# A change to a kernel

A Trainium2 kernel in raw Bass. Each change is traced through the code before it is run; then its result is given, and at the end why.

## The inputs

From the reference program:

~~~python
kernel_name = 'mk_xattn_ffn_d2_seqx_r4_a936d3'
~~~

The reference program's inputs, by name, type and shape:

~~~text
x: float32 [8, 256, 512]
ctx_2048: float32 [8, 256, 512]
mask_Bx1x2048_fk1: float32 [8, 1, 512]
mask_BxSx4224_bf0: bool [8, 256, 1056]
L0_xattn_Wq: float32 [256, 256]
L0_xattn_bq: float32 [256]
L0_xattn_Wk: float32 [256, 256]
L0_xattn_bk: float32 [256]
L0_xattn_Wv: float32 [256, 256]
L0_xattn_bv: float32 [256]
L0_ffn_weight1: bfloat16 [1408, 512]
L0_ffn_weight2: bfloat16 [1408, 512]
L0_ffn_weight3: bfloat16 [512, 1408]
L1_xattn_wq: float32 [512, 512]
L1_xattn_wk: float32 [512, 512]
L1_xattn_wv: float32 [512, 512]
L1_xattn_wo: float32 [512, 512]
L1_ffn_w1: float32 [1408, 512]
L1_ffn_w2: float32 [1408, 512]
L1_ffn_w3: float32 [512, 1408]
~~~

## The kernel

This version passes the check below. Parts that the changes do not touch are left out, as marked.

~~~python
from contextlib import ExitStack
import concourse.bass as bass
from concourse import mybir
F32 = mybir.dt.float32
BF16 = mybir.dt.bfloat16
FP16 = mybir.dt.float16
ALU = mybir.AluOpType
ACT = mybir.ActivationFunctionType
AX = mybir.AxisListType
P = 128
B = 8
S = 256
D = 512
F = 1408
DK = D // P
SK = S // P
FK = F // P
HEADS = 16
HD = S // HEADS
G = 4
NG = HEADS // G
# ... lines 22 to 34 left out
BLOCKS = F * D // QB
BPP = BLOCKS // P
SP_P = 88
ROUND = 1.5 * 2.0 ** 23
XS = 1024.0
HS = 64.0
def wait(eng, sem, value):
    if isinstance(value, int) and value <= 0:
        return
    eng.wait_ge(sem, value)
# ... lines 45 to 51 left out
    def __init__(self, eng, sem, base=0):
        self.eng, self.sem, self.base, self.n = eng, sem, base, 0
# ... lines 54 to 58 left out
    def sb(name, shape, dt):
        return ctx.enter_context(nc.sbuf_tensor(name, shape, dt))
    def ps(name, shape, dt=F32):
        return ctx.enter_context(nc.psum_tensor(name, shape, dt))
    def sem(name):
        return ctx.enter_context(nc.semaphore(name))
    return sb, ps, sem
def weights_block(nc, keep, dram, A):
    with ExitStack() as ctx:
        sb, ps, sem = make_tools(nc, ctx)
# ... lines 69 to 76 left out
        rep = sb("block_scale", [P, 3, BPP], BF16)
# ... lines 78 to 109 left out
        rep_in = sem("rep_in")
        scaled = sem("scaled")
        wq_done = sem("wq_done")
        turned = sem("turned")
# ... lines 114 to 129 left out
        jobs = []
# ... lines 131 to 138 left out
        with nc.Block() as block:
            @block.sync
            def _(sp):
                sp.dma_start(mk[:], A["mask"].rearrange("b o t -> (b o) t")).then_inc(mask_in, 16)
# ... lines 143 to 149 left out
                sp.dma_start(pk[:], dram["peak"].rearrange("w (p j) -> p w j", p=SP_P)).then_inc(peak_in, 16)
                sp.wait_ge(rep_done, 1)
                sp.dma_start(dram["rep"].rearrange("w (p j) -> p w j", p=SP_P), rp[:]).then_inc(rep_out, 16)
                sp.wait_ge(rep_out, 16)
                for v in range(3):
                    sp.dma_start(rep[:, v, :].rearrange("p (i j) -> p i j", j=width[v] // QB),
                                 blocks_of(dram["rep"], v)).then_inc(rep_in, 16)
                sp.wait_ge(mask_done, 1)
                sp.dma_start(dram["rowq"], rowq[:]).then_inc(mask_out, 16)
                sp.dma_start(dram["rowk"], rowk[:]).then_inc(mask_out, 16)
                sp.wait_ge(mask_out, 32)
            @block.gpsimd
            def _(pool):
                nc.gpsimd.memset(keep["identf"][:], 0.0).then_inc(const_a, 1)
                nc.gpsimd.memset(keep["identb"][:], 0.0).then_inc(const_a, 1)
# ... lines 165 to 170 left out
            def _(act):
# ... lines 172 to 178 left out
                for w in range(3):
                    if w < 2:
                        absolute(w + 1)
                    for n, (v, k, i, m) in enumerate(jobs):
                        if v == w and not on_dve(n):
                            act.wait_ge(turned, n + 1)
# ... lines 185 to 187 left out
            def _(pe):
# ... lines 189 to 199 left out
                for n, (w, k, i, m) in enumerate(jobs):
# ... lines 201 to 210 left out
                    last.then_inc(turned, 1)
            @block.vector
            def _(dve):
# ... lines 214 to 217 left out
                def parts(src, a, b, c):
# ... lines 219 to 231 left out
                for w in range(3):
                    dve.wait_ge(w_in[w], 16)
                    nc.vector.tensor_reduce(peak[:, w, :], wn[w][:].rearrange("p (n e) -> p n e", e=QB), AX.X, ALU.max,
                                            apply_absolute_value=True).then_inc(peak_done, 1)
                def ternary(w):
# ... lines 237 to 241 left out
                    nc.vector.scalar_tensor_tensor(keep["f1"][w][:].rearrange("p k f -> p (k f)"), wf[:],
                                                   thr[:, w:w + 1], tm[:], ALU.is_gt, ALU.subtract).then_inc(tern, 1)
# ... lines 244 to 247 left out
                nc.vector.tensor_reduce(psum_[:], pk[:], AX.X, ALU.add).then_inc(sum_done, 1)
# ... lines 249 to 265 left out
                for w in range(3):
                    by = rpeak[:, w, :].unsqueeze(2).broadcast_to([P, BPP, QB])
                    nc.vector.tensor_tensor(sc[:].rearrange("p (n e) -> p n e", e=QB),
                                            wn[w][:].rearrange("p (n e) -> p n e", e=QB), by, ALU.mult).then_inc(scaled, 1)
# ... lines 270 to 275 left out
                    if w:
                        dve.wait_ge(turned, first_of(w))
# ... lines 278 to 282 left out
                    dve.wait_ge(rep_in, 48)
                    by = rep[:, w, :].unsqueeze(2).broadcast_to([P, BPP, QB])
                    nc.vector.tensor_tensor(lo[:].rearrange("p (n e) -> p n e", e=QB),
                                            up[:].rearrange("p (n e) -> p n e", e=QB), by, ALU.mult).then_inc(wq_done, 1)
                    if w < 2:
                        ternary(w + 1)
                    for n, (v, k, i, m) in enumerate(jobs):
                        if v == w and on_dve(n):
                            dve.wait_ge(turned, n + 1)
                            nc.vector.tensor_copy(keep["f0"][w][:, k, P * i:P * (i + m)],
                                                  pt[n % 2][:, 0:P * m]).then_inc(turned_dve, 1)
                dve.wait_ge(turned_dve, sum(map(on_dve, range(len(jobs)))))
def head_attention_block(nc, keep, dram, A):
    with ExitStack() as ctx:
        sb, ps, sem = make_tools(nc, ctx)
# ... lines 298 to 303 left out
        bv = sb("bv", [P, S], F32)
# ... lines 305 to 312 left out
        tgt = sb("tgt", [P, SK, D], F32)
        st = sb("st", [P, SK, 6], F32)
# ... lines 315 to 322 stand in the diff
        Qs = sb("Qs", [STACK, NG, G, D], BF16)
        Ks = sb("Ks", [STACK, NG, G, D], BF16)
        prob = sb("prob", [P, DK, G, D], F32)
        vst = sb("vst", [P, DK, S], F32)
        vt = sb("vt", [P, 2, DK, G, 32], F32)
        nmx = sb("nmx", [P, 2, G, DK], F32)
        nmr = sb("nmr", [P, G, DK], F32)
        nmp = sb("nmp", [P, 3, G, DK], BF16)
        nrow = [sb(f"nrow{i}", [3 * G, D], BF16) for i in range(2)]
        U = sb("U", [P, D], F32)
        rs = sb("rs", [P, DK, G], F32)
        O = sb("O", [P, DK, S], F32)
        pB = [ps(f"pB{i}", [P, D]) for i in range(2)]
        pA = [ps(f"pA{i}", [P, D]) for i in range(4)]
# ... lines 337 to 343 stand in the diff
        filled = [sem(f"filled{i}") for i in range(NG)]
        maxrow = [sem(f"maxrow{i}") for i in range(NG)]
        x_t = A["x"].rearrange("b (k p) d -> b p k d", p=P)
# ... lines 347 to 353 stand in the diff
            (0, 0): [("q", 0, 1), ("k", 0, 1)], (0, 1): [("t", 3, -1)], (0, 2): [("nm", 1, 0)],
            (0, 3): [("o", 0, -1), ("o", 1, -1)],
# ... lines 356 to 360 left out
        def emptied(job, b):
            kind, i, ahead = job
            n = b + ahead
            if kind in "qk":
                return s["q_act"], 4 * n + 2 * i + (kind == "k") + 1
            if kind == "v":
                return s["v_dve"], 2 * n + i + 1
# ... lines 368 to 381 left out
        def a_unit(eng_wait, g_of, half, unit):
            return 8 * half + unit
        block = ctx.enter_context(nc.Block())
        def over_sequences(eng, body):
# ... lines 386 to 388 left out
            body(B - 2, False, False, True)
            body(B - 1, False, True, True)
        @block.sync
        def _(sp):
            for t, src in ((wq, "a0wqt"), (wk, "a0wkt"), (wv, "a0wvt")):
                sp.dma_start(t[:], A[src].rearrange("(k p) o -> p k o", p=P)).then_inc(s["w_in"], 16)
            for t, src in ((bq, "a0bq"), (bk, "a0bk")):
                sp.dma_start(t[:], A[src].rearrange("(k p) -> p k", p=P),
                             allow_slow_non_contiguous=True).then_inc(s["w_in"], 16)
            sp.dma_start(bv[:], A["a0bv"].partition_broadcast(P)).then_inc(s["w_in"], 16)
            def load_x(b):
                wait(sp, s["ln_done"], 2 * b)
                sp.dma_start(xin[:], x_t[b]).then_inc(s["x_in"], 16)
# ... lines 402 to 410 stand in the diff
            def store_parts(b, ot):
                for n, to in enumerate((dram["q"], dram["k"])):
                    sp.wait_ge(s["q_pool"], 4 * b + 2 * ot + n + 1)
                    sp.dma_start(to[b, :, P * ot:P * (ot + 1), :].rearrange("r p t -> p r t"),
                                 qp[n][:]).then_inc(q_out[n], 16)
            def fill(b, g):
                wait(sp, s["b_pe"], 64 * b + 16 * (g + 1) - 64)
# ... lines 418 to 421 left out
                for m in (3, 2, 1):
                    rows = slice(HD * r, HD * (r + m))
                    of = slice(4 * HD * g, 4 * HD * (g + 1))
                    part = dram["q"][b, Q_PART[r], of, :].rearrange("(d h) t -> d (h t)", d=HD)
                    parts = dram["k"][b, 0:m, of, :].rearrange("r (d h) t -> r d (h t)", d=HD)
                    sp.dma_start(Qs[rows, g, :, :].rearrange("p h t -> p (h t)"),
                                 part.unsqueeze(0).broadcast_to([m, HD, G * D])).then_inc(filled[g], 16)
                    sp.dma_start(Ks[rows, g, :, :].rearrange("p h t -> p (h t)"), parts).then_inc(filled[g], 16)
                    r += m
                rq, rk = dram["rowq"][b], dram["rowk"][b]
                sp.dma_start(Qs[MASK_ROW:MAX_ROW, g, :, :],
                             rq.unsqueeze(1).broadcast_to([MASK_ROWS, G, D])).then_inc(filled[g], 16)
                sp.dma_start(Ks[MASK_ROW:STACK, g, :, :],
                             rk.unsqueeze(1).broadcast_to([MASK_ROWS + 3, G, D])).then_inc(filled[g], 16)
# ... lines 436 to 443 stand in the diff
                fill(0, 2 * ot + 1)
            load_ctx(1)
            load_mrow(1)
            def body(b, first, last, ending):
                if not first:
                    wait(sp, s["out_done"], 2 * b - 1)
                    sp.dma_start(xres[:], x_t[b - 1]).then_inc(s["xr_in"], 16)
                if not ending:
                    load_x(b + 2)
                if not last:
# ... lines 454 to 462 stand in the diff
                    store_parts(b + 1, 1)
# ... lines 464 to 471 stand in the diff
                if not last:
                    fill(b + 1, 3)
            over_sequences(sp, body)
            sp.dma_start(xres[:], x_t[B - 1]).then_inc(s["xr_in"], 16)
            sp.wait_ge(s["out_done"], 2 * B + 1)
            sp.dma_start(x1_t[B - 1], xout[:]).then_inc(s["out_store"], 16)
            sp.wait_ge(s["out_store"], 16 * B + 16)
        @block.tensor
        def _(pe):
            def misc(job, b, first, last):
                kind, i, ahead = job
                n = b + ahead
                prev, at = before(job, b, first, last)
                wait(pe, *emptied(prev, at))
                run(kind, i, n)
            def run(kind, i, n):
                if kind in "qk":
# ... lines 489 to 496 left out
                    x.then_inc(s["q_pe"], 1)
                elif kind == "v":
# ... lines 499 to 503 left out
                    x.then_inc(s["v_pe"], 1)
# ... lines 505 to 516 left out
                else:
                    pe.wait_ge(s["t_done"], 4 * n + 4)
# ... lines 519 to 522 left out
            def row_scores(b, g, u):
                if u == 0:
                    pe.wait_ge(filled[g], FILL * (b + 1))
                wait(pe, s["max_done"], 64 * b + 16 * g + u - 3)
                j, tt = u // 4, u % 4
                nc.tensor.matmul(pA[tt][:], Qs[0:MAX_ROW, g, j, P * tt:P * (tt + 1)], Ks[0:MAX_ROW, g, j, :],
                                 start=True, stop=True).then_inc(s["a_pe"], 1)
            def column_scores(b, g, c, j):
                if c == 0 and j == 0:
                    pe.wait_ge(maxrow[g], 16 * (b + 1))
                wait(pe, s["exp_done"], 64 * b + 16 * g + 4 * c + j - 1)
                nc.tensor.matmul(pB[j % 2][:], Ks[:, g, j, P * c:P * (c + 1)], Qs[:, g, j, :],
                                 start=True, stop=True).then_inc(s["b_pe"], 1)
            def values(b, g, c):
                pe.wait_ge(s["exp_done"], 64 * b + 16 * g + 4 * c + 4)
                if c == 0:
                    wait(pe, s["av_act"], 4 * b + g)
                    pe.wait_ge(s["vt_ready"], 4 * b + g + 1)
                for j in range(G):
                    x = nc.tensor.matmul(pV[32 * j:32 * (j + 1), :], vt[:, g % 2, c, j, :], prob[:, c, j, :],
                                         start=(c == 0), stop=(c == DK - 1))
                x.then_inc(s["av_pe"], 1)
            pe.wait_ge(s["w_in"], 96)
            prev = None
            for job in PROLOGUE[:-1]:
                if prev:
                    wait(pe, *emptied(prev, 0))
                run(job[0], job[1], 0)
                prev = job
            for u in range(16):
                row_scores(0, 0, u)
            wait(pe, *emptied(prev, 0))
            run("nm", 0, 0)
            for u in range(8):
                row_scores(0, 1, u)
            def body(b, first, last, ending):
                for g in range(NG):
                    for c in range(DK):
                        ahead = g + 1 if c < 2 else g + 2
# ... lines 562 to 583 stand in the diff
            run("t", 3, B - 1)
            wait(pe, *emptied(("t", 3, 0), B - 1))
            run("o", 0, B - 1)
            wait(pe, *emptied(("o", 0, 0), B - 1))
# ... lines 588 to 595 stand in the diff
                    wait(act, s["q_pool"], 4 * b + 2 * i + n - 1)
                    nc.scalar.activation(qf[n][:], pM[:], ACT.Identity, bias=(bq4 if n == 0 else bk)[:, i:i + 1],
                                         scale=0.25 if n == 0 else 1.0).then_inc(s["q_act"], 1)
            def nm_evac(b, g):
                act.wait_ge(s["nm_pe"], 4 * b + g + 1)
                if g >= 2:
                    act.wait_ge(maxrow[g - 2], 16 * (b + 1))
                else:
                    wait(act, maxrow[g + 2], 16 * b)
# ... lines 605 to 612 stand in the diff
                    nc.scalar.activation(prob[:, c, j, :], pB[j % 2][:], ACT.Exp).then_inc(s["exp_done"], 1)
            def av_evac(b, g):
                act.wait_ge(s["av_pe"], 16 * b + 4 * g + 4)
                wait(act, s["t_pe"], 4 * b + g)
                nc.scalar.activation(U[:], pV[:], ACT.Copy).then_inc(s["av_act"], 1)
            q_evac(0, 0)
            q_evac(0, 1)
            nm_evac(0, 0)
# ... lines 621 to 639 stand in the diff
        def _(pool):
            carry = Carrier(nc.gpsimd, pjunk)
            nc.gpsimd.memset(halfpow[:], -0.5)
            nc.gpsimd.memset(pjunk[:], 0.0).then_inc(s["const_ln"], 1)
            nc.gpsimd.memset(vt[:], 0.0).then_inc(s["vt_zero"], 1)
            pool.wait_ge(s["vt_zero"], 1)
# ... lines 646 to 651 stand in the diff
                nc.gpsimd.tensor_tensor(rstd[:], mv[:, :, 1], halfpow[:], ALU.pow).then_inc(s["ln_rstd"], 1)
            def split(b, i, which=(0, 1)):
                for n in which:
                    e = 4 * b + 2 * i + n
                    base = 4 * e
                    pool.wait_ge(s["q_act"], e + 1)
                    if i == 0 and n == 0:
                        pool.wait_ge(s["mrow_in"], 16 * (b + 1))
                    wait(pool, q_out[n], 16 * (2 * b + i))
                    wait(pool, s["q_pool"], e)
                    nc.gpsimd.tensor_tensor(qf[n][:], qf[n][:], mrow[:], ALU.mult).then_inc(s["mrow_read"], 1)
                    pool.wait_ge(s["mrow_read"], e + 1)
                    carry()
                    nc.gpsimd.tensor_scalar(qp[n][:, 0, :], qf[n][:], 1.0, 0.0, ALU.mult, ALU.add).then_inc(s["plch"], 1)
                    pool.wait_ge(s["plch"], 3 * e + 1)
                    nc.gpsimd.tensor_tensor(qr[:], qf[n][:], qp[n][:, 0, :], ALU.subtract).then_inc(s["plch"], 1)
                    pool.wait_ge(s["plch"], 3 * e + 2)
                    carry()
                    nc.gpsimd.tensor_scalar(qp[n][:, 1, :], qr[:], 1.0, 0.0, ALU.mult, ALU.add).then_inc(s["plch"], 1)
                    pool.wait_ge(s["plch"], 3 * e + 3)
                    nc.gpsimd.tensor_tensor(qp[n][:, 2, :], qr[:], qp[n][:, 1, :], ALU.subtract).then_inc(s["q_pool"], 1)
            def max_parts(b, g):
                e = 4 * b + g
                src = nmx[:, g % 2, :, :]
                pool.wait_ge(s["max_done"], 16 * (e + 1))
                wait(pool, s["nm_pe"], e)
                wait(pool, s["nmp_done"], e)
                carry()
                nc.gpsimd.tensor_scalar(nmp[:, 0], src, 1.0, 0.0, ALU.mult, ALU.add).then_inc(s["nm_a"], 1)
                pool.wait_ge(s["nm_a"], 3 * e + 1)
                nc.gpsimd.tensor_tensor(nmr[:], src, nmp[:, 0], ALU.subtract).then_inc(s["nm_a"], 1)
                pool.wait_ge(s["nm_a"], 3 * e + 2)
                carry()
                nc.gpsimd.tensor_scalar(nmp[:, 1], nmr[:], 1.0, 0.0, ALU.mult, ALU.add).then_inc(s["nm_a"], 1)
                pool.wait_ge(s["nm_a"], 3 * e + 3)
# ... lines 687 to 694 stand in the diff
                    x = nc.gpsimd.tensor_scalar(vt[:, g % 2, c, :, 0:HD],
                                                vst[:, c, 4 * HD * g:4 * HD * (g + 1)].rearrange("p (j d) -> p j d", d=HD),
                                                msrc[:, c:c + 1], 1.0, ALU.mult, ALU.mult)
                    x.then_inc(s["vt_ready"] if c == DK - 1 else s["vcopy"], 1)
# ... lines 699 to 704 left out
            def body(b, first, last, ending):
                for g in range(NG):
# ... lines 707 to 720 left out
        def _(dve):
# ... lines 722 to 731 left out
            def ln_apply(b):
                dve.wait_ge(s["ln_rstd"], b + 1)
                wait(dve, s["q_pe"], 4 * b - 1)
                for k in range(SK):
                    nc.vector.tensor_scalar(tgt[:, k, :], xin[:, k, :], mv[:, k, 0:1], rstd[:, k:k + 1],
                                            ALU.subtract, ALU.mult).then_inc(s["ln_done"], 1)
            def maxima(b, g, u0, n):
                for u in range(u0, u0 + n):
                    dve.wait_ge(s["a_pe"], 64 * b + 16 * g + u + 1)
                    if u == 0:
                        wait(dve, s["nmp_done"], 4 * b + g - 1)
                    nc.vector.tensor_reduce(nmx[:, g % 2, u // 4, u % 4:u % 4 + 1], pA[u % 4][:], AX.X, ALU.max,
                                            negate=True).then_inc(s["max_done"], 1)
            def v_evac(b, i):
                dve.wait_ge(s["v_pe"], 2 * b + i + 1)
                if i == 0:
                    wait(dve, s["vt_ready"], 4 * b)
                for k in range(2):
                    x = nc.vector.tensor_tensor(vst[:, 2 * i + k, :], pM[:, S * k:S * (k + 1)], bv[:], ALU.add)
                    x.then_inc(s["v_dve"] if k else s["dch"], 1)
# ... lines 752 to 763 stand in the diff
                    wait(dve, s["o_pe"], 2 * b)
# ... lines 765 to 774 stand in the diff
            carry = Carrier(nc.vector, vjunk)
            step0 = Chain(dve, s["dch"])
            step0(nc.vector.memset(vjunk[:], 0.0))
            nc.vector.memset(start_junk[:, 0:1], 0.0).then_inc(s["out_done"], 1)
            nc.vector.memset(start_junk[:, 1:2], 0.0).then_inc(s["out_store"], 16)
            nc.vector.tensor_scalar(bq4[:], bq[:], 0.25, None, ALU.mult).then_inc(s["bias"], 1)
            ln_stats(0)
            ln_apply(0)
            v_evac(0, 0)
            v_evac(0, 1)
            ln_stats(1)
            ln_apply(1)
            maxima(0, 0, 0, 16)
            maxima(0, 1, 0, 8)
            def body(b, first, last, ending):
                for g in range(NG):
# ... lines 791 to 812 stand in the diff
def dense_block(nc, keep, dram, A, out):
    with ExitStack() as ctx:
        sb, ps, sem = make_tools(nc, ctx)
# ... lines 816 to 823 left out
        xh = sb("xh", [P, DK, S], FP16)
        xl = sb("xl", [P, DK, S], FP16)
        xt = sb("xt", [P, DK, S], F32)
# ... lines 827 to 839 stand in the diff
        v = [sb(f"v{h}", [P, SK, D], F32) for h in range(2)]
        cn = [sb(f"cn{h}", [P, SK, D], F32) for h in range(2)]
        ct = [sb(f"ct{h}", [P, DK, S], F32) for h in range(2)]
        pr = [sb(f"pr{h}", [P, SK, D], F32) for h in range(2)]
        pT = sb("pT", [P, DK, S], F32)
        oT = sb("oT", [P, DK, S], F32)
# ... lines 846 to 849 left out
        bank = [ps(f"double{i}", [P, 2, D]) for i in range(4)]
# ... lines 851 to 857 left out
        dve_did = sem("dve_did")
        ln_var = sem("ln_var2")
        ln_rstd = sem("ln_rstd2")
# ... lines 861 to 872 stand in the diff
        JOBS = (ups(0, 0) + [("turn", 0, 1, 0), ("down", 0, 0, 0)] + ups(0, 1)
                + [("turn", 1, 0, 0), ("down", 0, 1, 0), ("k", 1, 0, 0), ("q", 1, 0, 0), ("v", 1, 0, 0), ("turn", 1, 1, 0),
# ... lines 875 to 908 left out
        def over_pairs(eng, body):
            body(0)
            with eng.Fori(1, B // 2) as it:
                body(it)
        x_src = dram["x1"].rearrange("b (k p) d -> b p k d", p=P)
        o_dst = out.rearrange("b (k p) d -> b p k d", p=P)
        c_src = A["ctx"].rearrange("b (k p) d -> b p k d", p=P)
        ct_src = A["ctxt"].rearrange("b (k p) t -> b p k t", p=P)
# ... lines 917 to 923 stand in the diff
                sp.dma_start(wat[n][:], A[f"a1w{n}t"].rearrange("(k p) e -> p k e", p=P)).then_inc(w_in, 16)
            def contexts(it, h):
                sp.dma_start(cn[h][:], c_src[2 * it + h]).then_inc(c_in[h], 16)
                sp.dma_start(ct[h][:], ct_src[2 * it + h]).then_inc(c_in[h], 16)
            def body(it, last=False):
                for h in range(2):
                    wait(sp, made, made_at(it, find("av", 1, h)) - N)
                    contexts(it, h)
                for h in range(2):
                    sp.wait_ge(dve_did, dve_at(it, find("down", 2, h)) - (last and h == 1))
# ... lines 934 to 942 left out
        def _(pe):
# ... lines 944 to 948 left out
            def free(it, n):
                m = n - 4
                if m >= 0:
                    sem_, val = (dve_did, dve_at(it, m)) if turned_by(m) == "dve" else (act_did, act_at(it, m))
                else:
                    m += N
                    sem_, val = (dve_did, dve_at(it, m) - D_PER) if turned_by(m) == "dve" else (act_did, act_at(it, m) - A_PER)
# ... lines 956 to 963 left out
                        y = nc.tensor.transpose(ps_[:, k // 2, c:c + P], xn[:, t, P * k:P * (k + 1)], keep["identf"][:])
                return y
            def product(it, job, ps_):
                kind, l, h, i = job
                if kind == "up":
                    if i == 0:
                        pe.wait_ge(dve_did, turn_count("dve", it, l, h))
                    w = keep["f0"] if l == 0 else keep["f1"]
                    f0, m = UPS[i]
                    for e in range(m):
                        for n in range(2):
                            for k in range(DK):
                                for part in (xh, xl):
                                    y = nc.tensor.matmul(ps_[:, e, S * n:S * (n + 1)], w[n][:, k, P * (f0 + e):P * (f0 + e + 1)],
                                                         part[:, k, :], start=(k == 0 and part is xh),
                                                         stop=(k == DK - 1 and part is xl))
# ... lines 980 to 986 stand in the diff
                        for r in range(parts):
                            for t in range(SK):
                                y = nc.tensor.matmul(ps_[:, t, :], hid[:, r, f, P * t:P * (t + 1)], w[:, f, :],
                                                     start=(f == 0 and r == 0), stop=(f == FK - 1 and r == parts - 1))
                    return y
                if kind in "qk":
# ... lines 993 to 996 left out
                    for e in range(DK):
                        for k in range(DK):
                            y = nc.tensor.matmul(ps_[:, e // 2, (e % 2) * S:(e % 2 + 1) * S],
# ... lines 1000 to 1017 left out
                if kind == "pt":
                    pe.wait_ge(act_did, act_at(it, find("s", 1, h)))
                    for k in range(DK):
                        for t in range(SK):
                            c = (k % 2) * S + t * P
                            y = nc.tensor.transpose(ps_[:, k // 2, c:c + P], pr[h][:, t, P * k:P * (k + 1)],
                                                    keep["identf"][:])
                    return y
                if kind == "av":
                    pe.wait_ge(act_did, act_at(it, find("pt", 1, h)))
                    for e in range(DK):
                        for k in range(DK):
                            val = cn[h] if k < SK else v[h]
                            y = nc.tensor.matmul(ps_[:, e // 2, (e % 2) * S:(e % 2 + 1) * S],
# ... lines 1032 to 1034 left out
                pe.wait_ge(act_did, act_at(it, find("av", 1, h)))
                for t in range(SK):
                    for k in range(DK):
# ... lines 1038 to 1052 stand in the diff
                        continue
                    free(it, n)
                    if job[0] == "turn":
                        idx = ln_index(it, job[1], job[2]) + (6 if job[1:3] == (0, 0) else 0)
                        y = turn(it, job[1], job[2], bank[n % 4], 2 * idx + 2)
                    else:
                        y = product(it, job, bank[n % 4])
                    y.then_inc(made, 1)
            body(0)
            with pe.Fori(1, B // 2 - 1) as it:
                body(it)
            body(B // 2 - 1, True)
        @block.scalar
        def _(act):
            def part(it, n, job, count):
# ... lines 1068 to 1071 left out
                if kind == "turn":
                    if l == 1:
                        wait(act, made, made_at(it, find("v", 1, 1)) - N if h == 0 else made_at(it, find("v", 1, 0)))
# ... lines 1075 to 1077 left out
                elif kind == "up":
                    m = UPS[i][1]
                    wait(act, dve_did, dve_at(it, n) - 1)
# ... lines 1081 to 1084 left out
                else:
                    act.wait_ge(dve_did, dve_at(it, n))
# ... lines 1087 to 1102 left out
        def _(pool):
            nc.gpsimd.memset(halfpow[:], -0.5).then_inc(const, 1)
            pool.wait_ge(const, 1)
            def power(n):
                pool.wait_ge(ln_var, n + 1)
                wait(pool, ln_done, 2 * n)
# ... lines 1109 to 1113 left out
        def _(dve):
            def norm(it, l, h, step):
# ... lines 1116 to 1129 left out
                if p:
                    wait(dve, made, turn_count("made", it, *order[p - 1]))
                else:
                    wait(dve, made, turn_count("made", it, 2, 1) - N if not isinstance(it, int) or it else 0)
                for k in range(SK):
                    nc.vector.tensor_scalar(xn[:, k, :], x[:, h, k, :], mv[:, k, 0:1], rstd[:, k:k + 1],
                                            ALU.subtract, ALU.mult).then_inc(ln_done, 1)
            def part(it, n, job, count, acount, step):
# ... lines 1138 to 1140 left out
                if kind == "turn":
                    dve.wait_ge(act_did, acount)
                    nc.vector.scalar_tensor_tensor(xl[:].rearrange("p k t -> p (k t)"), flat, XS,
                                                   xh[:].rearrange("p k t -> p (k t)"), ALU.mult,
                                                   ALU.subtract).then_inc(dve_did, 1)
                elif kind == "up":
                    f0, m = UPS[i]
                    dve.wait_ge(act_did, acount)
                    a, b_ = src[:, 0:m, 0:S], src[:, 0:m, S:2 * S]
                    if i == 0:
                        o = find("down", l, 1 - h)
                        wait(dve, made, made_at(it, o) if h else made_at(it, o) - N)
# ... lines 1153 to 1162 stand in the diff
                        nc.vector.scalar_tensor_tensor(hid1[:, 1, f0:f0 + m, :], ga[:, 0:m], 0.5 * HS / XS,
                                                       hid1[:, 0, f0:f0 + m, :], ALU.mult,
# ... lines 1165 to 1171 stand in the diff
                elif kind == "s":
                    dve.wait_ge(made, count)
                    step(nc.vector.tensor_reduce(mx[:], src[:], AX.X, ALU.max, negate=True))
                    nc.vector.tensor_scalar(bias[:], mx[:], float(D) ** -0.5, None, ALU.mult).then_inc(dve_did, 1)
                else:
                    dve.wait_ge(made, count)
                    step(nc.vector.reciprocal(rinv[:], rsum[h][:]))
                    for t in range(SK):
                        y = nc.vector.scalar_tensor_tensor(x[:, h, t, :], src[:, t, :], rinv[:, t:t + 1], x[:, h, t, :],
                                                           ALU.mult, ALU.add)
                    y.then_inc(dve_did, 1)
                    dve.wait_ge(dve_did, dve_at(it, n))
# ... lines 1184 to 1208 stand in the diff
            lead = start.n
            def body(it, last=False, base=None):
                step = Chain(dve, chain, base)
                for n, job in enumerate(JOBS):
                    if not dves(job) or (last and job == ("turn", 0, 0, 0)):
                        continue
# ... lines 1215 to 1217 left out
                    if kind in ("down", "wo") and l < 2:
                        dve.wait_ge(dve_did, dve_at(it, n))
                        norm(it, l + 1, h, step)
                    elif kind == "down" and not last:
# ... lines 1222 to 1227 left out
def build(nc, A, out, stop_after=3):
    dram = {
        "peak": nc.dram_tensor("scr_peak", (3, BLOCKS), F32, kind="Internal").ap(),
        "rep": nc.dram_tensor("scr_rep", (3, BLOCKS), BF16, kind="Internal").ap(),
        "rowq": nc.dram_tensor("scr_rowq", (B, MASK_ROWS, D), BF16, kind="Internal").ap(),
        "rowk": nc.dram_tensor("scr_rowk", (B, MASK_ROWS + 3, D), BF16, kind="Internal").ap(),
        "q": nc.dram_tensor("scr_q", (B, 3, S, D), BF16, kind="Internal").ap(),
        "k": nc.dram_tensor("scr_k", (B, 3, S, D), BF16, kind="Internal").ap(),
        "x1": nc.dram_tensor("scr_x1", (B, S, D), F32, kind="Internal").ap(),
    }
    with ExitStack() as ctx:
        sb, ps, sem = make_tools(nc, ctx)
        keep = {
            "identf": sb("identf", [P, P], F32),
            "identb": sb("identb", [P, P], BF16),
            "f0": [sb("f0w1", [P, DK, F], BF16), sb("f0w2", [P, DK, F], BF16), sb("f0w3", [P, FK, D], BF16)],
# ... lines 1244 to 1267 left out
def kernel(**inputs):
# ... lines 1269 to 1272 left out
    arrays, A = {}, {}
    for name, of in list(_INS.items()) + list(_TURNED.items()):
        a = laid_out(name, np.asarray(inputs[of]))
        arrays[f"in_{name}"] = a
        A[name] = nc.dram_tensor(f"in_{name}", a.shape, mybir.dt.from_np(a.dtype), kind="ExternalInput").ap()
# ... lines 1278 to 1281 left out
~~~

## The check

Each version is built for the chip and then run in the instruction-level simulator with its race detector on. The run must end, and the outputs must be finite and agree with the reference within bounds. A version can fail by a data race, a semaphore race, a deadlock, NaN or inf, wrong values, a read of memory that it has not written, or a refusal by the build. The simulator fills memory that was never written with NaN and refuses most reads of bytes that still belong to an earlier tile.

## Change 1, to the kernel above

~~~diff
--- before.py
+++ after.py
@@ -315,8 +315,8 @@
         mv = sb("mv", [P, SK, 2], F32)
         rstd = sb("rstd", [P, SK], F32)
         mrow = sb("mrow", [P, D], F32)
+        mcol = sb("mcol", [P, B, DK], F32)
         msrc = sb("msrc", [P, DK], F32)
-        mtgt = sb("mtgt", [P, DK], F32)
         qf = [sb(f"qf{i}", [P, D], F32) for i in range(2)]
         qr = sb("qr", [P, D], F32)
         qp = [sb(f"qp{i}", [P, 3, D], BF16) for i in range(2)]
@@ -337,7 +337,7 @@
         pV = ps("pV", [P, D])
         pM = ps("pM", [P, D])
         names = ("w_in const_ln x_in  cx_in cx_read xr_in xr_read out_done out_store ln_stat ln_var ln_rstd ln_done "
-                 "mrow_in mrow_read msrc_in mtgt_in q_pe q_act q_mul q_pool q_store v_pe v_dve vt_ready a_pe max_done "
+                 "mrow_in mrow_read mcol_in msrc_set q_pe q_act q_mul q_pool q_store v_pe v_dve vt_ready a_pe max_done "
                  "nm_a nmp_done nm_pe nm_act b_pe exp_done av_pe av_act t_pe t_a t_done o_pe bias dch plch vt_zero vcopy")
         s = {n: sem(n) for n in names.split()}
         q_out = [sem(f"q_out{i}") for i in range(2)]
@@ -347,7 +347,7 @@
         c_t = A["ctx"].rearrange("b (k p) d -> b p k d", p=P)
         x1_t = dram["x1"].rearrange("b (k p) d -> b p k d", p=P)
         m_row = A["mask"]
-        m_col = A["mask"].rearrange("b o (k p) -> b p (o k)", p=P)
+        m_col = A["mask"].rearrange("b o (k p) -> p b (o k)", p=P)
         FILL = 16 * 8
         LNCH = 3
         MISC = {
@@ -402,9 +402,6 @@
             def load_ctx(b):
                 wait(sp, s["v_pe"], 2 * b)
                 sp.dma_start(cx[:], c_t[b]).then_inc(s["cx_in"], 16)
-            def load_msrc(b):
-                wait(sp, s["vt_ready"], 4 * b)
-                sp.dma_start(msrc[:], m_col[b], allow_slow_non_contiguous=True).then_inc(s["msrc_in"], 16)
             def load_mrow(b):
                 wait(sp, s["mrow_read"], 4 * b)
                 sp.dma_start(mrow[:], m_row[b, 0].partition_broadcast(P)).then_inc(s["mrow_in"], 16)
@@ -436,8 +433,8 @@
             load_x(0)
             load_mrow(0)
             load_ctx(0)
-            load_msrc(0)
             load_x(1)
+            sp.dma_start(mcol[:], m_col, allow_slow_non_contiguous=True).then_inc(s["mcol_in"], 16)
             for ot in range(2):
                 store_parts(0, ot)
                 fill(0, 2 * ot)
@@ -454,9 +451,6 @@
                     store_parts(b + 1, 0)
                     fill(b + 1, 0)
                 if not first:
-                    sp.wait_ge(s["t_done"], 4 * b)
-                sp.dma_start(mtgt[:], m_col[b], allow_slow_non_contiguous=True).then_inc(s["mtgt_in"], 16)
-                if not first:
                     sp.wait_ge(s["out_done"], 2 * b + 1)
                     sp.dma_start(x1_t[b - 1], xout[:]).then_inc(s["out_store"], 16)
                 if not last:
@@ -464,8 +458,6 @@
                     fill(b + 1, 1)
                 if not last:
                     fill(b + 1, 2)
-                if not last:
-                    load_msrc(b + 1)
                 if not ending:
                     load_mrow(b + 2)
                     load_ctx(b + 2)
@@ -562,22 +554,23 @@
                         nb, ng = (b, ahead) if ahead < NG else (b + 1, ahead - NG)
                         u0 = 8 + 4 * c if c < 2 else 4 * (c - 2)
                         jobs = [x for x in MISC.get((g, c), []) if present(x, first, last)]
-                        for j in range(G):
-                            column_scores(b, g, c, j)
-                            if not (last and ahead >= NG):
-                                row_scores(nb, ng, u0 + j)
-                            if j == 1 and jobs and jobs[0][0] == "t":
-                                misc(jobs.pop(0), b, first, last)
-                        if jobs:
-                            misc(jobs[0], b, first, last)
-                        if c:
-                            values(b, g, c - 1)
-                        elif g:
-                            values(b, g - 1, DK - 1)
-                        elif not first:
-                            values(b - 1, NG - 1, DK - 1)
-                        for x in jobs[1:]:
-                            misc(x, b, first, last)
+                        for half in range(2):
+                            for j in (2 * half, 2 * half + 1):
+                                column_scores(b, g, c, j)
+                                if not (last and ahead >= NG):
+                                    row_scores(nb, ng, u0 + j)
+                            if half:
+                                for x in jobs[1:]:
+                                    misc(x, b, first, last)
+                                continue
+                            if c:
+                                values(b, g, c - 1)
+                            elif g:
+                                values(b, g - 1, DK - 1)
+                            elif not first:
+                                values(b - 1, NG - 1, DK - 1)
+                            if jobs:
+                                misc(jobs[0], b, first, last)
             over_sequences(pe, body)
             values(B - 1, NG - 1, DK - 1)
             wait(pe, *emptied(("t", 2, 0), B - 1))
@@ -588,8 +581,8 @@
             run("o", 1, B - 1)
         @block.scalar
         def _(act):
-            def q_evac(b, i):
-                for n, name in enumerate("qk"):
+            def q_evac(b, i, which=(0, 1)):
+                for n in which:
                     act.wait_ge(s["q_pe"], 4 * b + 2 * i + n + 1)
                     if n == 0:
                         act.wait_ge(s["bias"], 1)
@@ -605,8 +598,8 @@
                 nc.scalar.activation(nrow[g % 2][:], pM[0:3 * G, :], ACT.Copy).then_inc(s["nm_act"], 1)
                 act.wait_ge(s["nm_act"], 4 * b + g + 1)
                 act.dma_start(Qs[MAX_ROW:MAX_ROW + 3, g, :, :], nrow[g % 2][:]).then_inc(maxrow[g], 16)
-            def exps(b, g, c):
-                for j in range(G):
+            def exps(b, g, c, half):
+                for j in (2 * half, 2 * half + 1):
                     act.wait_ge(s["b_pe"], 64 * b + 16 * g + 4 * c + j + 1)
                     if j == 0:
                         wait(act, s["av_pe"], 16 * b + 4 * (g - 1) + c + 1)
@@ -621,19 +614,22 @@
             def body(b, first, last, ending):
                 for g in range(NG):
                     for c in range(DK):
-                        exps(b, g, c)
+                        exps(b, g, c, 0)
                         if c == 0:
-                            if g < 2 and not last:
-                                q_evac(b + 1, g)
                             if g:
                                 av_evac(b, g - 1)
                             elif not first:
                                 av_evac(b - 1, NG - 1)
+                            if g < 2 and not last:
+                                q_evac(b + 1, g, (0,))
                         if c == 2:
                             if g < NG - 1:
                                 nm_evac(b, g + 1)
                             elif not last:
                                 nm_evac(b + 1, 0)
+                        exps(b, g, c, 1)
+                        if c == 0 and g < 2 and not last:
+                            q_evac(b + 1, g, (1,))
             over_sequences(act, body)
             av_evac(B - 1, NG - 1)
         @block.gpsimd
@@ -646,6 +642,7 @@
             nc.gpsimd.memset(vt[:, :, :, :, HD:HD + 1], 1.0).then_inc(s["vt_zero"], 1)
             pool.wait_ge(s["vt_zero"], 2)
             pool.wait_ge(s["const_ln"], 1)
+            pool.wait_ge(s["mcol_in"], 16)
             def ln_pow(b):
                 pool.wait_ge(s["ln_var"], b + 1)
                 wait(pool, s["ln_done"], 2 * b)
@@ -687,8 +684,10 @@
                 nc.gpsimd.tensor_tensor(nmp[:, 2], nmr[:], nmp[:, 1], ALU.subtract).then_inc(s["nmp_done"], 1)
             def value_group(b, g):
                 if g == 0:
+                    wait(pool, s["vt_ready"], 4 * b)
+                    nc.gpsimd.tensor_copy(msrc[:], mcol[:, b, :]).then_inc(s["msrc_set"], 1)
+                    pool.wait_ge(s["msrc_set"], b + 1)
                     pool.wait_ge(s["v_dve"], 2 * b + 2)
-                    pool.wait_ge(s["msrc_in"], 16 * (b + 1))
                 wait(pool, s["av_pe"], 16 * b + 4 * (g - 1))
                 carry()
                 for c in range(DK):
@@ -752,12 +751,11 @@
             def normalise(b, g):
                 e = 4 * b + g
                 dve.wait_ge(s["t_pe"], e + 1)
-                if g == 0:
-                    dve.wait_ge(s["mtgt_in"], 16 * (b + 1))
+                dve.wait_ge(s["mcol_in"], 16)
                 t4 = pM[:].rearrange("p (t j c) -> p t j c", t=DK, c=32)
                 nc.vector.reciprocal(rs[:], t4[:, :, :, HD]).then_inc(s["t_a"], 1)
                 dve.wait_ge(s["t_a"], 2 * e + 1)
-                nc.vector.tensor_tensor(rs[:], rs[:], mtgt[:].unsqueeze(2).broadcast_to([P, DK, G]),
+                nc.vector.tensor_tensor(rs[:], rs[:], mcol[:, b, :].unsqueeze(2).broadcast_to([P, DK, G]),
                                         ALU.mult).then_inc(s["t_a"], 1)
                 dve.wait_ge(s["t_a"], 2 * e + 2)
                 if g == 0:
@@ -765,10 +763,11 @@
                 nc.vector.tensor_tensor(O[:, :, 4 * HD * g:4 * HD * (g + 1)].rearrange("p t (j d) -> p t j d", d=HD),
                                         t4[:, :, :, 0:HD], rs[:].unsqueeze(3).broadcast_to([P, DK, G, HD]),
                                         ALU.mult).then_inc(s["t_done"], 1)
-            def residual(b):
-                dve.wait_ge(s["xr_in"], 16 * (b + 1))
-                dve.wait_ge(s["out_store"], 16 * b + 16)
-                for i in range(SK):
+            def residual(b, which=(0, 1)):
+                for i in which:
+                    if i == 0:
+                        dve.wait_ge(s["xr_in"], 16 * (b + 1))
+                        dve.wait_ge(s["out_store"], 16 * b + 16)
                     dve.wait_ge(s["o_pe"], 2 * b + i + 1)
                     nc.vector.tensor_tensor(xout[:, i, :], pM[:], xres[:, i, :], ALU.add).then_inc(s["out_done"], 1)
             dve.wait_ge(s["w_in"], 96)
@@ -791,22 +790,23 @@
                     for c in range(DK):
                         ahead = g + 1 if c < 2 else g + 2
                         nb, ng = (b, ahead) if ahead < NG else (b + 1, ahead - NG)
-                        if not (last and ahead >= NG):
-                            maxima(nb, ng, 8 + 4 * c if c < 2 else 4 * (c - 2), 4)
-                        if c == 1:
-                            if g:
-                                normalise(b, g - 1)
-                            elif not first:
-                                normalise(b - 1, NG - 1)
-                        if g == 0 and c == 3 and not first:
-                            residual(b - 1)
+                        u0 = 8 + 4 * c if c < 2 else 4 * (c - 2)
+                        for half in range(2):
+                            if not (last and ahead >= NG):
+                                maxima(nb, ng, u0 + 2 * half, 2)
+                            if c == 1 and half == 0:
+                                if g:
+                                    normalise(b, g - 1)
+                                elif not first:
+                                    normalise(b - 1, NG - 1)
+                            if g == 0 and c == 3 and not first:
+                                residual(b - 1, (half,))
+                            if g == 2 and c == 3 and not last:
+                                v_evac(b + 1, half)
                         if g == 2 and c == 1 and not ending:
                             ln_stats(b + 2)
                         if g == 2 and c == 2 and not ending:
                             ln_apply(b + 2)
-                        if g == 2 and c == 3 and not last:
-                            v_evac(b + 1, 0)
-                            v_evac(b + 1, 1)
             over_sequences(dve, body)
             normalise(B - 1, NG - 1)
             residual(B - 1)
@@ -827,13 +827,7 @@
         th = sb("th", [P, 2, S], F32)
         ga = sb("gate", [P, 2, S], F32)
         hv = sb("hv", [P, 2, S], F32)
-        hid0 = sb("hid0", [P, 2, FK, S], FP16)
-        rep_rows = sb("rep_rows", [SP_P, 2, P], BF16)
-        rep_top = sb("rep_top", [SP_P, 2], F32)
-        rep_two = sb("rep_two", [1, 2], F32)
-        hid_one = sb("hid_one", [1, 1], F32)
-        one_row = sb("one_row", [1, P], F32)
-        hid_scale = sb("hid_scale", [P, 2], F32)
+        hid0 = sb("hid0", [P, 3, FK, S], BF16)
         hid1 = sb("hid1", [P, 2, FK, S], FP16)
         qt = sb("qt", [P, DK, S], F32)
         kt = sb("kt", [P, DK, S], F32)
@@ -861,12 +855,6 @@
         ln_done = sem("ln_done2")
         chain = sem("dve_chain")
         chain_a = sem("act_chain")
-        rep_in = sem("rep_in2")
-        rep_peaked = sem("rep_peaked")
-        rep_turned = sem("rep_turned")
-        scale_one = sem("scale_one")
-        scale_all = sem("scale_all")
-        scale_done = sem("scale_done")
         UPS = [(f, min(2, FK - f)) for f in range(0, FK, 2)]
         def ups(l, h):
             return [("up", l, h, n) for n in range(len(UPS))]
@@ -917,7 +905,6 @@
         block = ctx.enter_context(nc.Block())
         @block.sync
         def _(sp):
-            sp.dma_start(rep_rows[:], dram["rep"][0:2].rearrange("w (p j) -> p w j", p=SP_P)).then_inc(rep_in, 16)
             for h in range(2):
                 sp.dma_start(x[:, h], x_src[h]).then_inc(x_in[h], 16)
             for n in ("q", "k", "v", "o"):
@@ -980,7 +967,7 @@
                     return y
                 if kind == "down":
                     w = (keep["f0"] if l == 0 else keep["f1"])[2]
-                    hid, parts = (hid0, 2) if l == 0 else (hid1, 2)
+                    hid, parts = (hid0, 3) if l == 0 else (hid1, 2)
                     for f in range(FK):
                         if f % 2 == 0:
                             pe.wait_ge(dve_did, dve_at(it, find("up", l, h, f // 2)))
@@ -1038,15 +1025,7 @@
                         y = nc.tensor.matmul(ps_[:, t, :], oT[:, k, P * t:P * (t + 1)], wat["o"][:, k, :],
                                              start=(k == 0), stop=(k == DK - 1))
                 return y
-            pe.wait_ge(rep_peaked, 1)
-            for w in range(2):
-                y = nc.tensor.matmul(bank[3][0:1, 0, P * w:P * w + SP_P], rep_top[:, w:w + 1],
-                                     keep["identf"][0:SP_P, 0:SP_P], start=True, stop=True)
-            y.then_inc(rep_turned, 1)
-            pe.wait_ge(scale_one, 1)
-            nc.tensor.matmul(bank[3][:, 1, 0:1], one_row[:], hid_one[:], start=True, stop=True).then_inc(scale_all, 1)
             turn(0, 0, 0, bank[(N - 2) % 4], 2).then_inc(made, 1)
-            pe.wait_ge(scale_done, 1)
             def body(it, last=False):
                 for n, job in enumerate(JOBS):
                     if last and job == ("turn", 0, 0, 0):
@@ -1153,10 +1132,11 @@
                     if l == 0:
                         step(nc.vector.scalar_tensor_tensor(ga[:, 0:m], th[:, 0:m], 1.0, a, ALU.add, ALU.mult))
                         step(nc.vector.tensor_tensor(hv[:, 0:m], ga[:, 0:m], b_, ALU.mult))
-                        step(nc.vector.tensor_scalar(hid0[:, 0, f0:f0 + m, :], hv[:, 0:m], hid_scale[:, 0:1], None, ALU.mult))
-                        nc.vector.scalar_tensor_tensor(hid0[:, 1, f0:f0 + m, :], hv[:, 0:m], hid_scale[:, 0:1],
-                                                       hid0[:, 0, f0:f0 + m, :], ALU.mult,
-                                                       ALU.subtract).then_inc(dve_did, 1)
+                        step(nc.vector.tensor_copy(hid0[:, 0, f0:f0 + m, :], hv[:, 0:m]))
+                        step(nc.vector.tensor_tensor(ga[:, 0:m], hv[:, 0:m], hid0[:, 0, f0:f0 + m, :], ALU.subtract))
+                        step(nc.vector.tensor_copy(hid0[:, 1, f0:f0 + m, :], ga[:, 0:m]))
+                        nc.vector.tensor_tensor(hid0[:, 2, f0:f0 + m, :], ga[:, 0:m], hid0[:, 1, f0:f0 + m, :],
+                                                ALU.subtract).then_inc(dve_did, 1)
                     else:
                         step(nc.vector.scalar_tensor_tensor(ga[:, 0:m], th[:, 0:m], 1.0, b_, ALU.add, ALU.mult))
                         step(nc.vector.tensor_scalar(hid1[:, 0, f0:f0 + m, :], ga[:, 0:m], 0.5 * HS / XS, None, ALU.mult))
@@ -1165,7 +1145,7 @@
                                                        ALU.subtract).then_inc(dve_did, 1)
                 elif kind == "down":
                     dve.wait_ge(made, count)
-                    s_ = hid_scale[:, 1:2] if l == 0 else 1.0 / HS
+                    s_ = 0.5 / (XS * XS) if l == 0 else 1.0 / HS
                     nc.vector.scalar_tensor_tensor(x[:, h].rearrange("p a b -> p (a b)"), flat, s_,
                                                    x[:, h].rearrange("p a b -> p (a b)"), ALU.mult,
                                                    ALU.add).then_inc(dve_did, 1)
@@ -1184,25 +1164,6 @@
             carry = Carrier(nc.vector, vjunk)
             start = Chain(dve, chain)
             start(nc.vector.memset(vjunk[:], 0.0))
-            start(nc.vector.memset(one_row[:], 1.0))
-            dve.wait_ge(rep_in, 16)
-            nc.vector.tensor_reduce(rep_top[:], rep_rows[:], AX.X, ALU.max,
-                                    apply_absolute_value=True).then_inc(rep_peaked, 1)
-            dve.wait_ge(rep_turned, 1)
-            turned = bank[3][0:1, 0, 0:2 * P].rearrange("p (w j) -> p w j", w=2)
-            start(nc.vector.tensor_reduce(rep_two[:], turned[:, :, 0:SP_P], AX.X, ALU.max))
-            start(nc.vector.tensor_tensor(hid_one[:], rep_two[:, 0:1], rep_two[:, 1:2], ALU.mult))
-            start(nc.vector.tensor_scalar(hid_one[:], hid_one[:], 1.0e-30, None, ALU.max))
-            start(nc.vector.reciprocal(hid_one[:], hid_one[:]))
-            bits = hid_one[:].bitcast(mybir.dt.int32)
-            start(nc.vector.tensor_scalar(bits, bits, 0x7F800000, None, ALU.bitwise_and))
-            nc.vector.tensor_scalar(hid_one[:], hid_one[:], 2.0 ** 14 / (2.0 * (XS * D) ** 2), None,
-                                    ALU.mult).then_inc(scale_one, 1)
-            dve.wait_ge(scale_all, 1)
-            start(nc.vector.tensor_copy(hid_scale[:, 0:1], bank[3][:, 1, 0:1]))
-            start(nc.vector.reciprocal(hid_scale[:, 1:2], hid_scale[:, 0:1]))
-            nc.vector.tensor_scalar(hid_scale[:, 1:2], hid_scale[:, 1:2], 0.5 / (XS * XS), None,
-                                    ALU.mult).then_inc(scale_done, 1)
             norm(0, 0, 0, start)
             part(0, N - 2, JOBS[N - 2], 1, 1, start)
             norm(0, 0, 1, start)
~~~

### Trace

1. The hunks, in diff order.
 - `mcol` [P, 8, 4] F32 replaces `mtgt`; `msrc` stays.
 - Semaphores `msrc_in`, `mtgt_in` become `mcol_in`, `msrc_set`.
 - `m_col` becomes "p b (o k)".
 - `load_msrc` is dropped. In the SP prologue `load_msrc(0)` goes, and one DMA into `mcol` is added after `load_x(1)`.
 - SP body: the `mtgt` load with its `t_done` wait, and `load_msrc(b + 1)`, go.
 - PE body: split into halves. `values` and the first misc job move between them.
 - ACT: `q_evac` gets `which`; `exps` gets `half`; `av_evac` and `nm_evac` sit between halves.
 - Pool: a wait on `mcol_in` at the top; `value_group` copies `mcol[:, b, :]` to `msrc`.
 - DVE: `normalise` reads `mcol`; `residual` and `v_evac` are split over halves.
 - Dense: `hid0` becomes [P, 3, 11, 256] BF16. The `rep_*`, `hid_one` and `hid_scale` setup is removed on SP, PE and DVE; three-part down product; scale constant 0.5/(XS*XS).

2. Shapes and legality of `mcol`. The tile is 8*4*4 = 128 bytes a partition. `A["mask"]` is (8, 1, 512), so "b o (k p) -> p b (o k)" with p=128 gives [128, 8, 4], equal to the tile. The source has element-sized runs, 32 per partition, 4096 in all; with 128 partitions it spreads over 16 engines at about 256 descriptors each, well under the 65,535 the Trainium skill gives under "DMA: Bandwidth & Descriptors". The flag `allow_slow_non_contiguous=True` is passed. Legal.

3. Who writes `mcol` before it is read? Only the SP DMA, `.then_inc(s["mcol_in"], 16)`. Pool waits `mcol_in` >= 16 once; DVE waits it in every `normalise`. The reads are ordered after the write. Whether the DMA is ever issued depends on its place in SP's stream.

4. SP prologue by hand, after the weight loads:
 - `load_x(0)`: `wait(sp, s["ln_done"], 2 * b)` with b=0 is value 0 and returns at once; `xin` loads, `x_in` = 16.
 - `load_mrow(0)`: wait value 0, passes.
 - `load_ctx(0)`: wait value 0, passes.
 - `load_x(1)`: value 2, an int above 0, so `eng.wait_ge(ln_done, 2)` is emitted.
 - Only then `sp.dma_start(mcol[:], m_col, ...)`.
 So the `mcol` DMA is issued only once `ln_done` reaches 2. In the old order `load_msrc(0)` stood before `load_x(1)` with a wait of 0.

5. Who raises `ln_done`? The printed increment is in DVE's `ln_apply`: for k in range(SK), `.then_inc(s["ln_done"], 1)`, two per sequence. The first, `ln_apply(0)`, starts with `dve.wait_ge(s["ln_rstd"], b + 1)`, that is 1. Its second wait, `q_pe` >= 4*0 - 1, is negative and drops out. DVE's prologue reaches it after the `memset` group, `bq4` and `ln_stats(0)`. The prologue memsets raise `out_done` and `out_store`, not `ln_done`. So `ln_done` = 2 needs `ln_rstd` = 1.

6. Who raises `ln_rstd`? Pool's `ln_pow`: `tensor_tensor(rstd[:], mv[:, :, 1], halfpow[:], ALU.pow).then_inc(s["ln_rstd"], 1)`. Is `ln_pow(0)` reached before the new wait? The Pool stream opens with memsets, `vt_zero` 1 and 2, `const_ln` 1, then `pool.wait_ge(s["mcol_in"], 16)`, and only afterwards `def ln_pow`. A Python function cannot be called before its def, so every `ln_pow` instruction follows the wait in Pool's own stream. The calls are in left-out lines 699 to 720, which are all later than the wait. The sequencer does not pass a wait, so Pool stands there.

7. The cycle, with values:
 - Pool: waits `mcol_in` >= 16, value 0, needs SP's DMA.
 - SP: waits `ln_done` >= 2, value 0, needs DVE's `ln_apply(0)`.
 - DVE: waits `ln_rstd` >= 1, value 0, needs Pool's `ln_pow(0)`.
 Could another engine break it? `mcol_in` is raised by one printed line only. ACT and PE raise neither `ln_done` nor `ln_rstd` in printed lines. DVE lines 722 to 731 are not shown; they stand where `ln_stats` is defined, whose role is `ln_var`, and `ln_rstd` and `ln_done` get their counts 1 and 2 per sequence from the lines quoted. A stray early increment there would also break the old version's protection of `xin`, since `load_x(1)` would overwrite it early. The cycle closes for every schedule, at the very start of this block.

8. Does the build refuse earlier? `hid0` goes from 2*11*256*2 = 11264 to 16896 bytes, +5632. A dense sum from printed shapes, with `wat`, `x` and `xn` assumed float32 and the second weight set equal to the first: weights and identities 68352; `xh`, `xl`, `xt` 8192; `th`, `ga`, `hv` 6144; `hid0` 16896; `hid1` 11264; `qt`, `kt` 8192; eight 4096 tiles 32768; `pT`, `oT` 8192; `wat` 32768; `x`, `xn` 12288. Total 205056 of about 212992. Small tiles are unseen, but some 7.9 KB remains. The down product multiplies BF16 by the BF16 `f0w3`, a matched pair. No refusal shows.

9. Remaining places, briefly.
 - `msrc` rewrite: `wait(pool, s["vt_ready"], 4 * b)` covers the previous sequence's last reader, and `msrc_set` >= b+1 orders the copy before its use; closed.
 - PE halves: `values(b, g, c-1)` needs `exp_done` = 64b+16g+4c, the previous c's exps, while ACT's first half of c needs `b_pe` from the two `column_scores` issued before it, and `av_pe` at 16b+4(g-1)+c+1 as before; no cross wait turns backward there.
 - Dense numbers: three bf16 parts of `hv`, and 0.5/(XS*XS) is the old scale with the normaliser taken out. `ga` is rewritten under `step` for the second part, with its reader, the `hv` product, before it in the chain; consistent.
 - Removed dense waits `scale_done` and `rep_peaked` had no other users in printed lines.

10. Weighing. The three-way wait of step 7 is certain and comes in the attention block's prologue, ahead of any arithmetic that the dense edits could disturb. The forecast is a stop with SP, Pool and DVE each waiting on the next.

Verdict before the run: it deadlocks (chance of passing: 3 in 100).

### Result

The version deadlocked.

~~~text
DeadlockException: Deadlock detected!
simulate(): machine quiescent with 25 timeline(s) still parked — deadlock:
  core 0 I-1029: parked on SemWait { wait: SyncWait { sync_type: semaphore, id: 138, ant_name: Some("ln_done"), wait_mode: sem_ge_imm, wait_value: Some(2), wait_reg: None }, receive_overhead_ns: 29 }
  core 0 I-3012: parked on SemWait { wait: SyncWait { sync_type: semaphore, id: 143, ant_name: Some("q_pe"), wait_mode: sem_ge_imm, wait_value: Some(1), wait_reg: None }, receive_overhead_ns: 4 }
  core 0 I-3977: parked on SemWait { wait: SyncWait { sync_type: semaphore, id: 141, ant_name: Some("mcol_in"), wait_mode: sem_ge_imm, wait_value: Some(16), wait_reg: None }, receive_overhead_ns: 8 }
  core 0 I-4657: parked on SemWait { wait: SyncWait { sync_type: semaphore, id: 137, ant_name: Some("ln_rstd"), wait_mode: sem_ge_imm, wait_value: Some(1), wait_reg: None }, receive_overhead_ns: 7 }
[cut]
~~~

## Trying a fix

Step 7 found this ring. The message fits it: I-1029 is parked at `ln_done` 2, the value SP waits for; I-3977, Pool, at `mcol_in` 16; I-4657, DVE, at `ln_rstd` 1. I-3012 at `q_pe` 1 only follows. The list is cut. The repair must issue the `mcol` DMA before `load_x(1)`.

~~~diff
--- before.py
+++ after.py
@@ -434,6 +434,6 @@
             load_mrow(0)
             load_ctx(0)
+            sp.dma_start(mcol[:], m_col, allow_slow_non_contiguous=True).then_inc(s["mcol_in"], 16)
             load_x(1)
-            sp.dma_start(mcol[:], m_col, allow_slow_non_contiguous=True).then_inc(s["mcol_in"], 16)
             for ot in range(2):
                 store_parts(0, ot)
~~~

Every SP wait ahead of the moved DMA has value 0 and drops out, so `mcol_in` reaches 16 without Pool or DVE. Pool can then reach `ln_pow(0)`, and `ln_done` can reach 2 for `load_x(1)`. The move adds no bytes and no count. What remains is a fault hidden so far: the halves against left-out Pool lines, the register-indexed `mcol[:, b, :]`, or the longer dense chain. The printed orders of the halves agree, so a pass is likely. Chance of passing: 87 in 100.

The patched version passed the check.

The run confirms that moving the `mcol` DMA frees the ring and that no second fault shows under the check; the patched version was not run on a chip. It cures the fault: both readers still wait for the data, and the single load stays. "The repair must issue" is too strong, since Pool's wait could likely move into `value_group` instead. "I-3012 at `q_pe` 1 only follows" rests on left-out PE lines.

## Why change 1 failed

The deciding rule is in-order issue on each engine's stream: a wait holds back everything queued behind it, a DMA included. The printed code gives the order of the waits and of the DMA.

Before the change, `load_msrc(0)` stood ahead of `load_x(1)` with a wait value of 0, and Pool waited for `msrc_in` only inside `value_group`.

A chip would hang too: the Trainium skill's page "Debugging Trainium Hangs" names unsatisfiable semaphore waits as a cause (not run).

The trace in hindsight. Step 7 decided it, on the values gathered in steps 4 to 6.

Recounted: 32 runs per partition, 256 per engine, `hid0` growth of 5632 and the dense total of 205056 all hold.

Step 6 left the calls of `ln_pow` to left-out lines, but the position of its def settles the order. Step 7 inferred the contents of the left-out `ln_stats`. Step 8 assumed dtypes for `wat`, `x` and `xn`. The build got through and the patched version passed, so the doubts in steps 8 and 9 about space, the PE halves and the dense numbers are closed for the check, though no run tested those hunks alone.

To carry over. When per-iteration loads become one load with a wait at the top of an engine's stream, list the waits ahead of that DMA on its issuing queue. Then check that none of them depends on work that the waiting engine does later.
